# A change to a kernel

A Trainium2 kernel in raw Bass. Each change is traced through the code before it is run; then its result is given, and at the end why.

## The inputs

From the reference program:

~~~python
kernel_name = 'mk_prb_d2_jaxref_r8_598f20'
~~~

The reference program's inputs, by name, type and shape:

~~~text
L0_attn_x: float32 [8, 512, 128]
L0_attn_gamma: float32 [128]
L0_attn_w_qkv: float32 [128, 3072]
L0_attn_w_out: float32 [1024, 128]
L0_attn_pm_k: float32 [16, 16, 64]
L0_attn_pm_v: float32 [16, 16, 64]
L0_ffn_Wg: float32 [8, 128, 128]
L0_ffn_Wu: float32 [8, 128, 128]
L0_ffn_Wd: float32 [8, 128, 128]
L0_ffn_Wr: float32 [128, 8]
L0_ffn_temperature: float32 [1]
L1_attn_w_qkv: float32 [128, 384]
L1_attn_w_out: float32 [128, 128]
L1_ffn_Wg: float32 [128, 8]
L1_ffn_bg: float32 [8]
L1_ffn_W1: float32 [8, 128, 128]
L1_ffn_b1: float32 [8, 128]
L1_ffn_W2: float32 [8, 128, 128]
L1_ffn_b2: float32 [8, 128]
~~~

## The kernel

This version passes the check below. Parts that the changes do not touch are left out, as marked.

~~~python
from contextlib import ExitStack
import math
import numpy as np
import concourse.bass as bass
from concourse import mybir
F32 = mybir.dt.float32
F32R = mybir.dt.float32r
BF16 = mybir.dt.bfloat16
F16 = mybir.dt.float16
ALU = mybir.AluOpType
ACT = mybir.ActivationFunctionType
AX = mybir.AxisListType.X
P = 128
BATCH = 8
S = 512
NT = S // P
H = 16
DH0 = 64
DH1 = P // H
SEG = 64
PM = 16
HH = H // 2
CH = HH // 2
NE = 8
GH = 4
NG = H // GH
VW = 32
NB = 7
MASKED = -1e30
# ... lines 30 to 32 left out
MROW = 96
# ... lines 34 to 46 left out
NMJ, NEJ = len(MAX_JOBS), len(EXP_JOBS)
TILE_ENDS = [max(n for n, job in enumerate(EXP_JOBS) if job[0] == i) for i in range(NT)]
PER = {
    "x_loaded": 16, "residual_loaded": 16, "stats0": 4, "moments0": 4, "scales0": 6, "xn_ready": 4, "h_ready": 4,
    "xT_made": 1, "hT_made": 1, "xT_copied": 1, "hT_copied": 1, "h_splits": 3, "x_splits": 2,
    "z_made": 1, "route0": 37, "route_tanh": 1, "route_exp": 2, "wT_made": 1, "wT_copied": 1,
    "v_made": 8, "v_copied": 8, "q_made": 16, "q_copied": 16, "q16_made": 16,
    "rough_made": 8, "rough_pm_made": 2, "max0": 18, "maxT_made": 2, "maxT_copied": 2, "max_stored": 32, "max_rows": 32,
# ... lines 55 to 68 left out
N1 = NMJ * NG
# ... lines 70 to 73 left out
LOADED = 3
# ... lines 75 to 80 left out
def bank_plan():
    jobs = []
    def expert(e):
        return [(("wb", e), "glu_c", e + 1), (("gate", e), "glu_a", e + 1), (("up", e), "glu_b", e + 1)]
    def q_jobs(a, heads, ahead):
# ... lines 86 to 112 stand in the diff
        if 0 <= slot - S_LAG < N1:
            jobs += [(("scores1", slot - S_LAG), "probs1_made", slot - S_LAG + 1)]
        if 0 <= slot - V_LAG < N1 and (slot - V_LAG) % NEJ == TILE_ENDS[0]:
            jobs += [(("pv1", (slot - V_LAG) // NEJ), "pv1_copied", (slot - V_LAG) // NEJ + 1)]
        jobs += [(("hidden", EXPERT_AT[slot]), "gelu_made", EXPERT_AT[slot] + 1)] if slot in EXPERT_AT else []
        jobs += [("xT", "xT_copied", 1 + PER["xT_copied"])] if slot == TURN_X else []
        jobs += [("z", "route0", 1 + PER["route0"])] if slot == TURN_Z else []
# ... lines 120 to 125 stand in the diff
    for job, sem, count in jobs:
        bank = next(k for k in age if k not in held)
# ... lines 128 to 133 left out
        plan[job] = (bank, last.get(bank))
        last[bank] = (sem, count)
    for job, (bank, before) in plan.items():
# ... lines 137 to 140 left out
PLAN = bank_plan()
START = {"x1_ready": 1, "stored": 1, "y1_turned": 1, "y1_copied": 1}
START.update({sem: PER[sem] for bank, (sem, count) in PLAN.values() if count <= 0})
def build(nc, ins, out):
    plan = PLAN
    with ExitStack() as ctx:
        def sb(name, shape, dt):
            return ctx.enter_context(nc.sbuf_tensor(name, shape, dt))
        sem = {name: ctx.enter_context(nc.semaphore(name)) for name in PER}
# ... lines 150 to 153 left out
        banks = ctx.enter_context(nc.psum_tensor("banks", [P, 8, 512], F32))
        ysum = banks[:, NB, :]
        def bank(job):
            return banks[:, plan[job][0], :]
# ... lines 158 to 167 left out
        gpm16 = sb("gpm16", [P, H * PM], F16)
        pmv = sb("pmv", [P, H // 2, P], F32)
# ... lines 170 to 182 left out
        identb = sb("identb", [P, P], BF16)
        mask0 = sb("mask0", [P, SEG], BF16)
        mask1 = sb("mask1", [P, S], BF16)
        selr = sb("selr", [P, CH, P], F32R)
# ... lines 187 to 189 left out
        QS = sb("QS", [P, LOADED, GH, S], BF16)
        KS = sb("KS", [P, LOADED, GH, S], BF16)
        QS8 = QS[:, 0:2, :, :].rearrange("p a h t -> p (a h) t")
        big = sb("big", [P, 12288], F32)
        q32 = big[:, 0:4096].rearrange("p (h t) -> p h t", h=HH)
        q16 = big[:, 4096:6144].bitcast(F16).rearrange("p (h t) -> p h t", h=HH)
        v = big[:, 6144:8192].rearrange("p (t n) -> p t n", t=NT)
        PT = big[:, 8192:12288].rearrange("p (t h q) -> p t h q", t=NT, h=HH)
# ... lines 198 to 206 left out
        xT = sb("xT", [P, S], F32)
        hT = sb("hT", [P, S], F32)
        xTs = [sb(f"xTs{i}", [P, S], F32R) for i in range(2)]
        hTs = [sb(f"hTs{i}", [P, S], F32R) for i in range(2)]
        hT16 = sb("hT16", [P, S], F16)
# ... lines 212 to 218 left out
        wT = sb("wT", [24, S], BF16)
        mx = sb("mx", [P, 4, NT, HH], F32)
        mp = sb("mp", [P, NT, 2, HH], BF16)
        mT = sb("mT", [2 * HH, S], BF16)
        ppm = sb("ppm", [P, S], F32)
        rds = [sb(f"rds{i}", [P, S], F32R) for i in range(2)]
        spread = sb("spread", [P, 2, S], F32)
        oT = sb("oT", [P, 2, S], F32)
# ... lines 227 to 242 left out
        mrows0 = nc.dram_tensor("mrows0", [2, 2, HH, S], BF16, kind="Internal").ap()
# ... lines 244 to 257 left out
        def _(sp):
            for name in staged:
                sp.dma_start(place[name], ins[name]).then_inc(s_load, 16)
            for name, t in direct.items():
# ... lines 262 to 265 left out
                sp.dma_start(dst, src).then_inc(s_load, 16)
# ... lines 267 to 272 stand in the diff
                sp.wait_ge(sem["x1_ready"], up("x1_ready", 0))
# ... lines 274 to 286 stand in the diff
                                 pq[:, 0, part:part + 1, :].broadcast_to([P, n, S])).then_inc(sem["parts_stored"], 16)
                for parts, first in K_TERMS:
                    sp.wait_ge(sem["rope"], up("rope", 7 + (4, 6, 7)[parts - 1]))
                    sp.dma_start(scratch[1, first:first + parts].rearrange("m p t -> p m t"), pq[:, 1, 0:parts, :]).then_inc(sem["parts_stored"], 16)
                sp.wait_ge(sem["parts_stored"], up("parts_stored", PER["parts_stored"]))
# ... lines 292 to 296 left out
                def rows_group(g):
                    sp.wait_ge(sem["maxT1_copied"], up("maxT1_copied", g + 1))
                    sp.dma_start(mrows1[g].rearrange("j h t -> (j h) t"), mT1[:, g % 2, :]).then_inc(sem[f"max1_stored{g % 2}"], 16)
                    sp.wait_ge(sem[f"max1_stored{g % 2}"], up(f"max1_stored{g % 2}", 16 * (g // 2 + 1)))
                    sp.dma_start(QS[MROW:MROW + 2, g % LOADED, :, :], mrows1[g]).then_inc(sem[f"max1_rows{g % 2}"], 16)
                for g in range(LOADED):
                    load_group(g)
                for g in range(NG):
                    rows_group(g)
# ... lines 306 to 311 stand in the diff
        @block.tensor
        def _(pe):
            pe.wait_ge(s_load, 16 * loads)
            pe.wait_ge(s_set, SETUP_KEYS)
            for h in range(H):
                r, c = DH0 * (h % 2), h // 2
                rows = slice(r, r + DH0)
                mm = pe.matmul(banks[:, 2 * (h % 2) + c // 4, P * (c % 4):P * (c % 4) + P], place["wqT"][rows, P * c:P * c + P],
# ... lines 320 to 333 left out
            def turn(o, src, wait, dt=F32, rows=P):
                o = o if dt == F32 else o.bitcast(BF16)
                for t in range(NT):
                    wait(t)
                    mm = pe.transpose(o[0:rows, P * t:P * (t + 1)], src(t), (ident if dt == F32 else identb[:, :]))
                return mm
            def turn_h(up, claim):
                turn(claim("hT"), lambda t: hn[:, t, :], lambda t: pe.wait_ge(sem["h_ready"], up("h_ready", t + 1)))\
                    .then_inc(sem["hT_made"], 1)
            def queries(up, claim, a, heads):
                pe.wait_ge(sem["h_splits"], up("h_splits", 2))
                for h in heads:
                    o = claim(("q", a, h))
                    three(o, [w[:, HH * a + h, :] for w in aq], [m[:, :] for m in hTs]).then_inc(sem["q_made"], 1)
            def values0(up, claim, a, tiles):
                for t in tiles:
# ... lines 350 to 355 stand in the diff
            def route_product(up, claim):
                z = claim("z")
                pe.wait_ge(sem["xT_copied"], up("xT_copied", 1))
                for t in range(NT):
                    mm = pe.matmul(z[:, NE * t:NE * (t + 1)], xT[:, P * t:P * (t + 1)], wr, start=True, stop=True)
                mm.then_inc(sem["z_made"], 1)
            def turn_weights(up, claim):
                turn(claim("wT"), lambda t: wp[:, t, :], lambda t: pe.wait_ge(sem["route0"], up("route0", PER["route0"])) if t == 0 else None,
                     BF16, rows=24).then_inc(sem["wT_made"], 1)
            def up_first(name, n):
                return START.get(name, 0) + n
            freed = {}
            def claim_first(job):
                before = freed.get(plan[job][0])
# ... lines 370 to 386 stand in the diff
                    return b * PER[name] + START.get(name, 0) + n
                def up_next(name, n):
                    return up(name, n + PER[name])
                def claim(job):
                    before = plan[job][1]
                    pe.wait_ge(sem[before[0]], up(*before))
                    return bank(job)
                def expert0(e):
                    o = claim(("wb", e))
                    pe.wait_ge(sem["wT_copied"], up("wT_copied", 1))
                    pe.matmul(o, selw[:, e, :], wT[:, :], start=True, stop=True).then_inc(sem["wb_made"], 1)
                    o = claim(("gate", e))
                    pe.wait_ge(sem["x_splits"], up("x_splits", 2))
# ... lines 400 to 407 stand in the diff
                        pe.wait_ge(sem["y1_copied"], up("y1_copied", 0))
                    pe.matmul(ysum, wd[:, e, :], glc[:, e % 2, :], start=(e == 0), stop=(e == NE - 1),
                              skip_group_check=True).then_inc(sem["down0_added"], 1)
# ... lines 411 to 414 left out
                def out0(a, c):
# ... lines 416 to 449 stand in the diff
                    pe.matmul(o, gpm[:, P * a:P * (a + 1)], hT[:, :], start=False, stop=True, skip_group_check=True)\
                        .then_inc(sem["pm_scores"], 1)
                    pe.wait_ge(sem["max_rows"], up("max_rows", 16 * (a + 1)))
                    for t in range(NT):
# ... lines 454 to 458 left out
                        for w in range(2):
                            k = P * t + SEG * w
                            mm = pe.matmul(o[SEG * w:SEG * (w + 1), :].rearrange("p (h q) -> p h q", h=HH), hT[:, k:k + SEG],
                                           q32[:, :, k:k + SEG], start=False, stop=True, skip_group_check=True)
# ... lines 463 to 469 stand in the diff
                        pe.matmul(o[32 * j:32 * j + 32, :], epm[:, j, :], ppm[:, :], start=True, stop=False,
                                  skip_group_check=True)
                    for t in range(NT):
                        pe.wait_ge(sem["probs_masked"], up("probs_masked", 8 * a + 2 * t + 2))
                        for h in range(HH):
                            j = h % 4
# ... lines 476 to 503 stand in the diff
                queries(up_next, claim, 0, range(Q_FIRST, HH))
                turn(claim("x1T"), lambda t: xn1[:, t, :], lambda t: pe.wait_ge(sem["xn1_ready"], up("xn1_ready", t + 1)))\
# ... lines 506 to 508 left out
                for t in range(NT):
                    mm = pe.matmul(o[:, NE * t:NE * (t + 1)], xT[:, P * t:P * (t + 1)], wgate, start=True, stop=True)
# ... lines 511 to 529 left out
                        down1(e - 1)
# ... lines 531 to 536 stand in the diff
                    if m % NMJ == 0:
# ... lines 538 to 559 left out
                    mm.then_inc(sem["scores1_made"], 1)
# ... lines 561 to 574 left out
                for slot in range(SLOTS):
# ... lines 576 to 589 left out
                    for g in range(NG):
                        if slot == maxima_slot(g) + 1:
                            turn(claim(("maxT1", g)), lambda t: mp1[:, t, :, :].rearrange("p c h -> p (c h)"),
                                 lambda t: pe.wait_ge(sem["max1_parts"], up("max1_parts", 3 * (g + 1))) if t == 0 else None,
                                 BF16, rows=2 * GH).then_inc(sem["maxT1_made"], 1)
                        if slot == values_slot(g) + 1:
# ... lines 596 to 601 stand in the diff
                values0(up_next, claim, 0, range(2, NT))
                pe.wait_ge(sem["ocT_copied"], up("ocT_copied", 1))
                pe.matmul(ysum, wo1, ocT, start=False, stop=True, skip_group_check=True).then_inc(sem["out1_added"], 1)
# ... lines 605 to 608 left out
        def _(scalar):
            def copy(up, dst, src, made, n, done):
                scalar.wait_ge(sem[made], up(made, n))
                scalar.activation(dst, src, ACT.Copy).then_inc(sem[done], 1)
            def queries(up, a, heads):
                for h in heads:
                    copy(up, q32[:, h, :], bank(("q", a, h)), "q_made", HH * a + h + 1, "q_copied")
            def values0(up, a, tiles):
                for t in tiles:
                    copy(up, v[:, t, :], bank(("v", a, t)), "v_made", NT * a + t + 1, "v_copied")
            def route_tanh(up):
                scalar.wait_ge(sem["route0"], up("route0", 1))
                scalar.activation(rt[:, 1, :, :], rt[:, 0, :, :], ACT.Tanh, scale=0.5).then_inc(sem["route_tanh"], 1)
            def route_exp(up):
                scalar.wait_ge(sem["route0"], up("route0", 5))
# ... lines 624 to 633 left out
            with scalar.Fori(0, BATCH) as b:
                def up(name, n):
                    return b * PER[name] + START.get(name, 0) + n
                def up_next(name, n):
                    return up(name, n + PER[name])
                def tanh0(e):
                    scalar.wait_ge(sem["gate_made"], up("gate_made", e + 1))
                    if e >= 2:
                        scalar.wait_ge(sem["glu_a"], up("glu_a", e - 1))
# ... lines 643 to 659 stand in the diff
                        scalar.wait_ge(sem["scores_made"], up("scores_made", NT * a + t + 1))
                        for w in range(2):
                            rows = slice(SEG * w, SEG * (w + 1))
                            scalar.activation(PT[rows, t, :, SEG * w:SEG * (w + 1)],
                                              bank(("scores", a, t))[rows, :].rearrange("p (h q) -> p h q", h=HH),
# ... lines 665 to 677 stand in the diff
                scalar.wait_ge(sem["v1_filled"], up("v1_filled", 2))
                copy(up, v1[:, :, :, 0:DH1].rearrange("p t h d -> p (t h) d"), bank("v1").rearrange("p (n d) -> p n d", d=DH1),
# ... lines 680 to 697 left out
                        scalar.wait_ge(sem["scores1_made"], up("scores1_made", m + 1))
# ... lines 699 to 759 left out
                def up(name, n):
                    return b * PER[name] + START.get(name, 0) + n
# ... lines 762 to 781 left out
                pool.wait_ge(sem["pv_made"], up("pv_made", 2 * CH))
# ... lines 783 to 799 left out
        def _(dve):
# ... lines 801 to 814 left out
            prepare(dve.tensor_copy(mask0[:, :], place["mask0"]))
            prepare(dve.tensor_copy(mask1[:, :], place["mask1"]))
            prepare(dve.tensor_copy(selr[:, :, :], place["selr"].rearrange("p (a b) -> p a b", a=CH)))
# ... lines 818 to 859 left out
            def step(up, name, ins_):
                count[name] += 1
                ins_.then_inc(sem[name], 1)
                dve.wait_ge(sem[name], up(name, count[name]))
            def moments0(up):
                dve.wait_ge(sem["x_loaded"], up("x_loaded", 16))
                moments(up, 0, xin)
            def norm0(up, stored):
                norm(up, 0, xin, xn, "xn_ready")
                dve.wait_ge(sem["scales0"], up("scales0", 6))
                if stored is not None:
                    dve.wait_ge(sem["stored"], stored)
                for t in range(NT):
                    dve.wait_ge(sem["xn_ready"], up("xn_ready", t + 1))
                    dve.tensor_scalar(hn[:, t, :], xn[:, t, :], sc[:, 5, t:t + 1], None, ALU.mult).then_inc(sem["h_ready"], 1)
            def split_h(up):
                dve.wait_ge(sem["hT_copied"], up("hT_copied", 1))
                split(up, hTs, hT, "h_splits", 1)
                dve.tensor_copy(hT16[:, :], hT[:, :]).then_inc(sem["h_splits"], 1)
            def queries16(up, a, heads):
# ... lines 880 to 885 stand in the diff
            R = [rt[:, i, :, :] for i in range(16)]
# ... lines 887 to 892 left out
                step(up, "route0", dve.tensor_scalar(R[0], bank("z")[:, 0:NT * NE].rearrange("p (t e) -> p t e", t=NT), rtemp, None, ALU.mult))
                step(up, "route0", dve.tensor_scalar(R[2], R[0], LOGIT_LOWER, None, ALU.is_ge))
                step(up, "route0", dve.scalar_tensor_tensor(R[3], R[0], 0.0, R[2], ALU.is_le, ALU.mult))
            def route_distance(up):
                dve.wait_ge(sem["route_tanh"], up("route_tanh", 1))
                step(up, "route0", dve.tensor_scalar(R[7], R[1], 0.5, 0.5 - CENTER, ALU.mult, ALU.add))
                step(up, "route0", dve.scalar_tensor_tensor(R[4], R[7], -1.0, R[7], ALU.mult, ALU.min))
            def route_sum(up):
                dve.wait_ge(sem["route_exp"], up("route_exp", 2))
                step(up, "route0", dve.tensor_tensor(R[8], R[5], R[3], ALU.mult))
                step(up, "route0", dve.reduce_sum(T[0], R[8], AX))
                step(up, "route0", dve.tensor_scalar(T[1], T[0], 1e-8, None, ALU.is_lt))
# ... lines 905 to 907 left out
                step(up, "route0", dve.tensor_tensor(R[9], key, wide(T[2]), ALU.is_equal))
                step(up, "route0", dve.tensor_tensor(R[10], R[9], rank[:, :, :], ALU.mult))
                step(up, "route0", dve.reduce_max(T[3], R[10], AX))
                step(up, "route0", dve.tensor_tensor(pick, R[10], wide(T[3]), ALU.is_equal))
                if k == 0:
                    step(up, "route0", dve.scalar_tensor_tensor(R[12], R[11], -4.0, R[4], ALU.mult, ALU.add))
            def route_fallback(up):
                step(up, "route0", dve.tensor_tensor(R[11], R[11], R[13], ALU.add))
                step(up, "route0", dve.tensor_tensor(R[12], R[6], R[11], ALU.mult))
                step(up, "route0", dve.reduce_sum(T[4], R[12], AX))
                step(up, "route0", dve.tensor_scalar(T[5], T[4], 1e-8, None, ALU.max))
                step(up, "route0", dve.reciprocal(T[6], T[5]))
                step(up, "route0", dve.tensor_tensor(R[13], R[12], wide(T[6]), ALU.mult))
            def route_choose(up):
                step(up, "route0", dve.tensor_tensor(R[14], R[13], R[8], ALU.subtract))
                step(up, "route0", dve.tensor_tensor(R[9], R[14], wide(T[1]), ALU.mult))
                step(up, "route0", dve.tensor_tensor(R[10], R[9], R[8], ALU.add))
                step(up, "route0", dve.reduce_sum(T[7], R[10], AX))
                step(up, "route0", dve.tensor_scalar(T[8], T[7], 1e-8, None, ALU.max))
                step(up, "route0", dve.reciprocal(T[9], T[8]))
                step(up, "route0", dve.tensor_tensor(R[11], R[10], wide(T[9]), ALU.mult))
            def route_parts(up):
                step(up, "route0", dve.tensor_scalar(R[12], R[11], 0.5, None, ALU.mult))
                step(up, "route0", dve.tensor_copy(wp[:, :, 0:NE], R[12]))
                step(up, "route0", dve.tensor_tensor(R[13], R[12], wp[:, :, 0:NE], ALU.subtract))
                step(up, "route0", dve.tensor_copy(wp[:, :, NE:2 * NE], R[13]))
                step(up, "route0", dve.tensor_tensor(wp[:, :, 2 * NE:3 * NE], R[13], wp[:, :, NE:2 * NE], ALU.subtract))
                assert count["route0"] == PER["route0"], count
            def copy_weights(up):
                dve.wait_ge(sem["wT_made"], up("wT_made", 1))
                dve.tensor_copy(wT[:, :], bank("wT").bitcast(BF16)[0:24, 0:S]).then_inc(sem["wT_copied"], 1)
            def up_first(name, n):
                return START.get(name, 0) + n
            moments0(up_first)
# ... lines 942 to 947 stand in the diff
            route_sum(up_first)
            route_nearest(up_first, 0)
# ... lines 950 to 954 left out
            with dve.Fori(0, BATCH) as b:
                def up(name, n):
                    return b * PER[name] + START.get(name, 0) + n
                def up_next(name, n):
                    return up(name, n + PER[name])
                def glu_fn(e):
                    dve.wait_ge(sem["tanh_made"], up("tanh_made", e + 1))
                    if e:
                        dve.wait_ge(sem["glu_c"], up("glu_c", e))
                    dve.scalar_tensor_tensor(glu[:, :], act[:, e % 2, :], 1.0, bank(("gate", e)), ALU.add, ALU.mult).then_inc(sem["glu_a"], 1)
                    dve.wait_ge(sem["up_made"], up("up_made", e + 1))
                    dve.wait_ge(sem["glu_a"], up("glu_a", e + 1))
                    dve.tensor_tensor(glu[:, :], glu[:, :], bank(("up", e)), ALU.mult).then_inc(sem["glu_b"], 1)
                    dve.wait_ge(sem["glu_b"], up("glu_b", e + 1))
# ... lines 969 to 1020 stand in the diff
                    .then_inc(sem["x1_ready"], 1)
# ... lines 1022 to 1038 left out
                for j in range(2):
# ... lines 1040 to 1046 left out
                    step(up, "rope", dve.tensor_tensor(tmp[:, 3, :], tmp[:, 2, :], pq[:, j, 0, :], ALU.subtract))
                    step(up, "rope", dve.tensor_copy(pq[:, j, 1, :], tmp[:, 3, :]))
# ... lines 1049 to 1054 stand in the diff
                    dve.reciprocal(rdn[:, :, :], o[:, :, :, DH1]).then_inc(sem["o1_ready"], 1)
                    dve.wait_ge(sem["o1_ready"], up("o1_ready", 2 * g + 1))
# ... lines 1057 to 1059 left out
                for slot in range(SLOTS):
# ... lines 1061 to 1091 left out
                    if slot == TURN_Z + 8:
                        route_fallback(up_next)
                    if slot == TURN_Z + 11:
# ... lines 1095 to 1100 stand in the diff
                    .then_inc(sem["out_ready"], 1)
SETUP_KEYS = H // 2
SETUP_ALL = SETUP_KEYS + 10 + 2 * 5 + 8 + 3
CLEARED = 6
def kernel(**inputs):
# ... lines 1106 to 1112 left out
    for name, a in arrays.items():
        feed[f"in_{name}"] = a
        ins[name] = nc.dram_tensor(f"in_{name}", a.shape, _mybir.dt.from_np(a.dtype), kind="ExternalInput").ap()
# ... lines 1116 to 1133 left out
    pmv = np.zeros((H // 2, HH, PM, 2, DH0), np.float32)
# ... lines 1135 to 1151 left out
    out["mask0"] = np.tile(np.where(np.arange(SEG)[None, :] > r[:, None] % SEG, MASKED, 0.0), (1, 1)).astype(np.float32)
# ... lines 1153 to 1169 left out
~~~

## The check

Each version is built for the chip and then run in the instruction-level simulator with its race detector on. The run must end, and the outputs must be finite and agree with the reference within bounds. A version can fail by a data race, a semaphore race, a deadlock, NaN or inf, wrong values, a read of memory that it has not written, or a refusal by the build. The simulator fills memory that was never written with NaN and refuses most reads of bytes that still belong to an earlier tile. The race detector takes semaphore waits and drains, with what follows from them, as order. Queue order serves between TensorE's matmuls and transposes, except in the row-tile case below; on another engine it does not order a compute instruction's write after an earlier compute instruction's read, whatever the distance. It also counts as data races, when nothing orders them, two engines on one PSUM bank and 32-partition quadrant, reads included; two matmuls from different row tiles of one tiling mode into one bank and quadrant; and two Pool instructions in which different Q7 cores both read or both write the same 16 partitions, the cores being counted from each operand's start partition. A wait on an engine's compute instruction covers its earlier compute instructions. Most reads of SBUF or PSUM bytes last written under another tensor's name are refused, padding included.

## Change 1, to the kernel above

~~~diff
--- before.py
+++ after.py
@@ -86,27 +86,33 @@
         return [(("q", a, h), "q_copied", HH * a + h + 1 + ahead * PER["q_copied"]) for h in heads]
     def v_jobs(a, tiles, ahead):
         return [(("v", a, t), "v_copied", NT * a + t + 1 + ahead * PER["v_copied"]) for t in tiles]
+    def rough_jobs(a, ahead):
+        return [(("rough_pm", a), "max0", 9 * a + 1 + ahead * PER["max0"])] + \
+               [(("rough", a, t), "max0", 9 * a + 2 + t + ahead * PER["max0"]) for t in range(NT)]
+    def pv_jobs(a, c):
+        return [(("pv", a, c), "oT_made", CH * a + c + 1), (("spread", a, c), "spread_copied", CH * a + c + 1)]
     for a in range(2):
-        jobs += v_jobs(a, range(NT), 0) + q_jobs(a, range(HH), 0) if a else []
-        jobs += [(("rough_pm", a), "max0", 9 * a + 1)]
-        jobs += [(("rough", a, t), "max0", 9 * a + 2 + t) for t in range(NT)]
-        jobs += expert(4 * a)
-        jobs += [(("maxT", a), "maxT_copied", a + 1)]
-        jobs += expert(4 * a + 1)
         jobs += [(("pm_scores", a), "pm_probs", a + 1)]
         jobs += [(("scores", a, t), "probs_made", 8 * a + 2 * t + 2) for t in range(NT)]
         jobs += [("hT", "hT_copied", 1 + PER["hT_copied"])] if a else []
+        jobs += expert(4 * a) + expert(4 * a + 1)
+        jobs += [(("den", a), "rden_made", 3 * a + 1)]
+        jobs += q_jobs(1, range(HH), 0) if a == 0 else []
         jobs += expert(4 * a + 2)
-        jobs += [(("den", a), "rden_made", 3 * a + 1)]
+        jobs += pv_jobs(a, 0)
+        jobs += rough_jobs(1, 0) if a == 0 else []
+        jobs += pv_jobs(a, 1) + pv_jobs(a, 2)
+        jobs += [(("maxT", 1), "maxT_copied", 2)] if a == 0 else []
+        jobs += pv_jobs(a, 3)
         jobs += expert(4 * a + 3)
-        for c in range(CH):
-            jobs += [(("spread", a, c), "spread_copied", 4 * a + c + 1), (("pv", a, c), "oT_made", 4 * a + c + 1)]
+        jobs += v_jobs(1, range(NT), 0) if a == 0 else []
     jobs += q_jobs(0, range(Q_FIRST), 1)
     jobs += [("y0", "x1_ready", 1)]
     jobs += q_jobs(0, range(Q_FIRST, HH), 1)
     jobs += [("x1T", "x1T_copied", 1), ("z1", "route1", 1), ("v1", "v1_copied", 1), ("pick", "route1", 7)]
     jobs += [(("rope", j), "rope", (1, 2, 8, 9)[j]) for j in range(4)]
     jobs += [(("hidden", e), "gelu_made", e + 1) for e in range(NE) if e not in EXPERT_AT.values()]
+    jobs += rough_jobs(0, 1)
     for slot in range(SLOTS):
         if slot < N1:
             jobs += [(("rough1", slot), "max1", slot + 1)]
@@ -120,6 +126,7 @@
         for g in range(NG):
             jobs += [(("maxT1", g), "maxT1_copied", g + 1)] if slot == maxima_slot(g) + 1 else []
             jobs += [(("o1", g), "o1_ready", 2 * g + 2)] if slot == values_slot(g) + 1 else []
+    jobs += [(("maxT", 0), "maxT_copied", 1 + PER["maxT_copied"])]
     jobs += v_jobs(0, range(2), 1) + [("ocT", "ocT_copied", 1)] + v_jobs(0, range(2, NT), 1)
     jobs += [("wT", "wT_copied", 1 + PER["wT_copied"]), ("y1", "out_ready", 1)]
     plan, age, last, held = {}, list(range(NB)), {}, set()
@@ -267,6 +274,12 @@
             for name, n in START.items():
                 sp.sem_inc(sem[name], n)
             sp.dma_start(xin[:, :, :], x_d[0].rearrange("(t p) d -> p t d", p=P)).then_inc(sem["x_loaded"], 16)
+            def rows0(up, a):
+                sp.wait_ge(sem["maxT_copied"], up("maxT_copied", a + 1))
+                sp.dma_start(mrows0[a].rearrange("j h t -> (j h) t"), mT[:, :]).then_inc(sem["max_stored"], 16)
+                sp.wait_ge(sem["max_stored"], up("max_stored", 16 * (a + 1)))
+                sp.dma_start(QS8[MROW:MROW + 2, :, :], mrows0[a]).then_inc(sem["max_rows"], 16)
+            rows0(lambda name, n: START.get(name, 0) + n, 0)
             with sp.Fori(0, BATCH) as b:
                 def up(name, n):
                     return b * PER[name] + START.get(name, 0) + n
@@ -274,13 +287,9 @@
                 sp.dma_start(x[:, :, :], x_d[bass.ds(b, 1), :, :].rearrange("a (t p) d -> p (a t) d", p=P)).then_inc(sem["residual_loaded"], 16)
                 sp.wait_ge(sem["xn_ready"], up("xn_ready", NT))
                 sp.dma_start(xin[:, :, :], x_d[bass.ds(b + 1, 1), :, :].rearrange("a (t p) d -> p (a t) d", p=P)).then_inc(sem["x_loaded"], 16)
-                for a in range(2):
-                    sp.wait_ge(sem["maxT_copied"], up("maxT_copied", a + 1))
-                    if a:
-                        sp.wait_ge(sem["scores_made"], up("scores_made", NT * a))
-                    sp.dma_start(mrows0[a].rearrange("j h t -> (j h) t"), mT[:, :]).then_inc(sem["max_stored"], 16)
-                    sp.wait_ge(sem["max_stored"], up("max_stored", 16 * (a + 1)))
-                    sp.dma_start(QS8[MROW:MROW + 2, :, :], mrows0[a]).then_inc(sem["max_rows"], 16)
+                sp.wait_ge(sem["scores_made"], up("scores_made", NT))
+                sp.nop(nofuse=True)
+                rows0(up, 1)
                 for part, first, n in Q_TERMS:
                     sp.wait_ge(sem["rope"], up("rope", (4, 6, 7)[part]))
                     sp.dma_start(scratch[0, first:first + n].rearrange("m p t -> p m t"),
@@ -306,6 +315,9 @@
                     if g + 2 >= LOADED and g + 2 < NG:
                         sp.wait_ge(sem["scores1_made"], up("scores1_made", NEJ * (g + 3 - LOADED)))
                         load_group(g + 2)
+                sp.wait_ge(sem["scores1_made"], up("scores1_made", N1))
+                sp.nop(nofuse=True)
+                rows0(lambda name, n: up(name, n + PER[name]), 0)
                 sp.wait_ge(sem["out_ready"], up("out_ready", 1))
                 sp.dma_start(out_d[bass.ds(b, 1), :, :].rearrange("a (t p) d -> p (a t) d", p=P), yout[:, :, :]).then_inc(sem["stored"], 16)
             sp.wait_ge(sem["stored"], BATCH * PER["stored"] + START["stored"])
@@ -350,6 +362,30 @@
                     o = claim(("v", a, t))
                     three(o, [m[:, P * t:P * (t + 1)] for m in hTs], [w[:, S * a:S * (a + 1)] for w in wv])\
                         .then_inc(sem["v_made"], 1)
+            def rough0(up, claim, a):
+                o = claim(("rough_pm", a))
+                pe.wait_ge(sem["h_splits"], up("h_splits", 3))
+                for t in range(NT):
+                    mm = pe.matmul(o[:, P * t:P * (t + 1)], hT16[:, P * t:P * (t + 1)],
+                                   gpm16[:, P * a:P * (a + 1)], start=True, stop=True)
+                mm.then_inc(sem["rough_pm_made"], 1)
+                for t in range(NT):
+                    o = claim(("rough", a, t))
+                    pe.matmul(o.rearrange("p (h k) -> p h k", h=HH), identb[:, :],
+                              mask0[:, :].rearrange("p (o k) -> p o k", o=1).broadcast_to([P, HH, SEG]),
+                              start=True, stop=False, skip_group_check=True)
+                    for h in range(HH):
+                        if t == 0:
+                            pe.wait_ge(sem["q16_made"], up("q16_made", HH * a + h + 1))
+                        for w in range(2):
+                            k = P * t + SEG * w
+                            mm = pe.matmul(o[SEG * w:SEG * (w + 1), SEG * h:SEG * (h + 1)], q16[:, h, k:k + SEG],
+                                           hT16[:, k:k + SEG], start=False, stop=(h == HH - 1), skip_group_check=True)
+                    mm.then_inc(sem["rough_made"], 1)
+            def turn_maxima0(up, claim, a):
+                turn(claim(("maxT", a)), lambda t: mp[:, t, :, :].rearrange("p c h -> p (c h)"),
+                     lambda t: pe.wait_ge(sem["max0"], up("max0", 9 * (a + 1))) if t == 0 else None,
+                     BF16, rows=2 * HH).then_inc(sem["maxT_made"], 1)
             def turn_x(up, claim):
                 turn(claim("xT"), lambda t: xn[:, t, :], lambda t: pe.wait_ge(sem["xn_ready"], up("xn_ready", t + 1)))\
                     .then_inc(sem["xT_made"], 1)
@@ -370,17 +406,20 @@
                 if before:
                     pe.wait_ge(sem[before[0]], up_first(*before))
                 name = job if isinstance(job, str) else job[0]
-                freed[plan[job][0]] = {"hT": ("hT_copied", 1), "xT": ("xT_copied", 1), "z": ("route0", 1), "wT": ("wT_copied", 1),
+                freed[plan[job][0]] = {"rough_pm": ("max0", 1), "maxT": ("maxT_copied", 1),
+                                       "rough": ("max0", 2 + job[-1] if name == "rough" else 0), "hT": ("hT_copied", 1), "xT": ("xT_copied", 1), "z": ("route0", 1), "wT": ("wT_copied", 1),
                                        "q": ("q_copied", job[-1] + 1 if name == "q" else 0),
                                        "v": ("v_copied", job[-1] + 1 if name == "v" else 0)}[name]
                 return bank(job)
             turn_h(up_first, claim_first)
             queries(up_first, claim_first, 0, range(HH))
+            rough0(up_first, claim_first, 0)
+            turn_maxima0(up_first, claim_first, 0)
             turn_x(up_first, claim_first)
             route_product(up_first, claim_first)
             values0(up_first, claim_first, 0, range(NT))
             turn_weights(up_first, claim_first)
-            for name, n in (("q_copied", HH), ("v_copied", NT), ("xT_copied", 1), ("wT_copied", 1)):
+            for name, n in (("q_copied", HH), ("v_copied", NT), ("maxT_copied", 1), ("xT_copied", 1), ("wT_copied", 1)):
                 pe.wait_ge(sem[name], up_first(name, n))
             with pe.Fori(0, BATCH) as b:
                 def up(name, n):
@@ -400,8 +439,6 @@
                     three(o, [w[:, e, :] for w in wg], [m[:, :] for m in xTs]).then_inc(sem["gate_made"], 1)
                     o = claim(("up", e))
                     three(o, [w[:, e, :] for w in wu], [m[:, :] for m in xTs]).then_inc(sem["up_made"], 1)
-                    if e:
-                        down0(e - 1)
                 def down0(e):
                     pe.wait_ge(sem["glu_c"], up("glu_c", e + 1))
                     if e == 0:
@@ -416,34 +453,24 @@
                     pe.wait_ge(sem["oT_made"], up("oT_made", CH * a + c + 1))
                     pe.matmul(ysum, wo0[:, CH * a + c, :], oT[:, c % 2, :], start=False, stop=False,
                               skip_group_check=True).then_inc(sem["out0_added"], 1)
+                def weighted_values0(a, c):
+                    o = claim(("pv", a, c))
+                    if c == 0:
+                        pe.wait_ge(sem["v_copied"], up("v_copied", NT * (a + 1)))
+                    pe.matmul(o, pmv[:, CH * a + c, :], ppm[:, :], start=True, stop=False, skip_group_check=True)
+                    for t in range(NT):
+                        for r in range(2):
+                            h = 2 * c + r
+                            mm = pe.matmul(o[DH0 * r:DH0 * (r + 1), P * t:P * (t + 1)], v[:, t, DH0 * h:DH0 * (h + 1)],
+                                           PT[:, t, h, :], start=False, stop=True, skip_group_check=True)
+                    mm.then_inc(sem["pv_made"], 1)
+                    o = claim(("spread", a, c))
+                    if c == 0:
+                        pe.wait_ge(sem["rden_made"], up("rden_made", 3 * (a + 1)))
+                    pe.matmul(o, selr[:, c, :], rds[0][:, :], start=True, stop=False, skip_group_check=True)
+                    pe.matmul(o, selr[:, c, :], rds[1][:, :], start=False, stop=True, skip_group_check=True)\
+                        .then_inc(sem["spread_made"], 1)
                 for a in range(2):
-                    if a:
-                        values0(up, claim, a, range(NT))
-                        queries(up, claim, a, range(HH))
-                    o = claim(("rough_pm", a))
-                    pe.wait_ge(sem["h_splits"], up("h_splits", 3))
-                    for t in range(NT):
-                        mm = pe.matmul(o[:, P * t:P * (t + 1)], hT16[:, P * t:P * (t + 1)],
-                                       gpm16[:, P * a:P * (a + 1)], start=True, stop=True)
-                    mm.then_inc(sem["rough_pm_made"], 1)
-                    for t in range(NT):
-                        o = claim(("rough", a, t))
-                        pe.matmul(o.rearrange("p (h k) -> p h k", h=HH), identb[:, :],
-                                  mask0[:, :].rearrange("p (o k) -> p o k", o=1).broadcast_to([P, HH, SEG]),
-                                  start=True, stop=False, skip_group_check=True)
-                        for h in range(HH):
-                            if t == 0:
-                                pe.wait_ge(sem["q16_made"], up("q16_made", HH * a + h + 1))
-                            for w in range(2):
-                                k = P * t + SEG * w
-                                mm = pe.matmul(o[SEG * w:SEG * (w + 1), SEG * h:SEG * (h + 1)], q16[:, h, k:k + SEG],
-                                               hT16[:, k:k + SEG], start=False, stop=(h == HH - 1), skip_group_check=True)
-                        mm.then_inc(sem["rough_made"], 1)
-                    expert0(4 * a)
-                    turn(claim(("maxT", a)), lambda t: mp[:, t, :, :].rearrange("p c h -> p (c h)"),
-                         lambda t: pe.wait_ge(sem["max0"], up("max0", 9 * (a + 1))) if t == 0 else None,
-                         BF16, rows=2 * HH).then_inc(sem["maxT_made"], 1)
-                    expert0(4 * a + 1)
                     o = claim(("pm_scores", a))
                     pe.wait_ge(sem["maxT_copied"], up("maxT_copied", a + 1))
                     pe.matmul(o, selpm[:, :], mT[:, :], start=True, stop=False, skip_group_check=True)
@@ -463,7 +490,8 @@
                         mm.then_inc(sem["scores_made"], 1)
                     if a:
                         turn_h(up_next, claim)
-                    expert0(4 * a + 2)
+                    expert0(4 * a)
+                    expert0(4 * a + 1)
                     o = claim(("den", a))
                     pe.wait_ge(sem["pm_probs"], up("pm_probs", a + 1))
                     for j in range(4):
@@ -476,28 +504,28 @@
                             mm = pe.matmul(o[32 * j:32 * j + 32, P * t:P * (t + 1)], esel[:, h // 4, :], PT[:, t, h, :],
                                            start=False, stop=(h >= 4), skip_group_check=True)
                     mm.then_inc(sem["den_made"], 1)
+                    down0(4 * a)
+                    if a == 0:
+                        queries(up, claim, 1, range(HH))
+                    expert0(4 * a + 2)
+                    down0(4 * a + 1)
+                    weighted_values0(a, 0)
+                    if a == 0:
+                        rough0(up, claim, 1)
+                    weighted_values0(a, 1)
+                    out0(a, 0)
+                    weighted_values0(a, 2)
+                    out0(a, 1)
+                    if a == 0:
+                        turn_maxima0(up, claim, 1)
+                    down0(4 * a + 2)
+                    weighted_values0(a, 3)
+                    out0(a, 2)
                     expert0(4 * a + 3)
-                    for c in range(CH):
-                        o = claim(("spread", a, c))
-                        if c == 0:
-                            pe.wait_ge(sem["rden_made"], up("rden_made", 3 * (a + 1)))
-                        pe.matmul(o, selr[:, c, :], rds[0][:, :], start=True, stop=False, skip_group_check=True)
-                        pe.matmul(o, selr[:, c, :], rds[1][:, :], start=False, stop=True, skip_group_check=True)\
-                            .then_inc(sem["spread_made"], 1)
-                        o = claim(("pv", a, c))
-                        if c == 0:
-                            pe.wait_ge(sem["v_copied"], up("v_copied", NT * (a + 1)))
-                        pe.matmul(o, pmv[:, CH * a + c, :], ppm[:, :], start=True, stop=False, skip_group_check=True)
-                        for t in range(NT):
-                            for r in range(2):
-                                h = 2 * c + r
-                                mm = pe.matmul(o[DH0 * r:DH0 * (r + 1), P * t:P * (t + 1)], v[:, t, DH0 * h:DH0 * (h + 1)],
-                                               PT[:, t, h, :], start=False, stop=True, skip_group_check=True)
-                        mm.then_inc(sem["pv_made"], 1)
-                        if c:
-                            out0(a, c - 1)
-                    out0(a, CH - 1)
-                down0(NE - 1)
+                    out0(a, 3)
+                    if a == 0:
+                        values0(up, claim, 1, range(NT))
+                    down0(4 * a + 3)
                 queries(up_next, claim, 0, range(Q_FIRST))
                 turn(claim("y0"), lambda t: yT[:, P * t:P * (t + 1)],
                      lambda t: pe.wait_ge(sem["y0_copied"], up("y0_copied", 1)) if t == 0 else None).then_inc(sem["y0_turned"], 1)
@@ -531,6 +559,7 @@
                 for e in range(NE):
                     if e not in EXPERT_AT.values():
                         hidden(e)
+                rough0(up_next, claim, 0)
                 def rough_job(m):
                     g, (t, h0, k, w) = m // NMJ, MAX_JOBS[m % NMJ]
                     o = claim(("rough1", m))
@@ -596,6 +625,7 @@
                             turn(claim(("o1", g)), lambda t: ov[:, g % 2, P * t:P * (t + 1)],
                                  lambda t: pe.wait_ge(sem["pv1_copied"], up("pv1_copied", g + 1)) if t == 0 else None)\
                                 .then_inc(sem["o1_turned"], 1)
+                turn_maxima0(up_next, claim, 0)
                 values0(up_next, claim, 0, range(2))
                 turn(claim("ocT"), lambda t: o1v[:, t, :, :].rearrange("p h d -> p (h d)"),
                      lambda t: pe.wait_ge(sem["o1_ready"], up("o1_ready", 2 * NG)) if t == 0 else None).then_inc(sem["ocT_made"], 1)
@@ -643,17 +673,13 @@
                     if e == 0:
                         scalar.wait_ge(sem["y1_turned"], up("y1_turned", 0))
                     scalar.activation(act[:, e % 2, :], bank(("gate", e)), ACT.Tanh, scale=0.5).then_inc(sem["tanh_made"], 1)
+                def spread0(a, c):
+                    n = CH * a + c
+                    if n >= 2:
+                        scalar.wait_ge(sem["oT_made"], up("oT_made", n - 1))
+                    copy(up, spread[:, c % 2, :], bank(("spread", a, c)), "spread_made", n + 1, "spread_copied")
                 for a in range(2):
-                    if a:
-                        scalar.wait_ge(sem["pv_made"], up("pv_made", CH))
-                        values0(up, a, range(NT))
-                        scalar.wait_ge(sem["scores_made"], up("scores_made", NT))
-                        queries(up, a, range(HH))
-                    tanh0(4 * a)
-                    tanh0(4 * a + 1)
                     scalar.wait_ge(sem["pm_scores"], up("pm_scores", a + 1))
-                    if a:
-                        scalar.wait_ge(sem["pv_made"], up("pv_made", CH))
                     scalar.activation(ppm[:, :], bank(("pm_scores", a)), ACT.Exp).then_inc(sem["pm_probs"], 1)
                     scalar.wait_ge(sem["pt_zeroed"], up("pt_zeroed", 2))
                     for t in range(NT):
@@ -665,13 +691,17 @@
                                               ACT.Exp).then_inc(sem["probs_made"], 1)
                     if a:
                         copy(up_next, hT[:, :], bank("hT"), "hT_made", 1, "hT_copied")
+                    tanh0(4 * a)
+                    tanh0(4 * a + 1)
+                    if a == 0:
+                        queries(up, 1, range(HH))
                     tanh0(4 * a + 2)
+                    for c in range(CH):
+                        spread0(a, c)
                     tanh0(4 * a + 3)
-                    for c in range(CH):
-                        n = CH * a + c
-                        if n >= 2:
-                            scalar.wait_ge(sem["oT_made"], up("oT_made", n - 1))
-                        copy(up, spread[:, c % 2, :], bank(("spread", a, c)), "spread_made", n + 1, "spread_copied")
+                    if a == 0:
+                        scalar.wait_ge(sem["pv_made"], up("pv_made", CH))
+                        values0(up, 1, range(NT))
                 copy(up, yT, ysum, "down0_added", NE, "y0_copied")
                 queries(up_next, 0, range(HH))
                 copy(up, xT[:, :], bank("x1T"), "x1T_made", 1, "x1T_copied")
@@ -880,6 +910,23 @@
                 for h in heads:
                     dve.wait_ge(sem["q_copied"], up("q_copied", HH * a + h + 1))
                     dve.tensor_copy(q16[:, h, :], q32[:, h, :]).then_inc(sem["q16_made"], 1)
+            def maxima0(up, a):
+                dve.wait_ge(sem["rough_pm_made"], up("rough_pm_made", a + 1))
+                count["max0"] = 9 * a
+                step(up, "max0", dve.reduce_max(mx[:, 0, :, :], bank(("rough_pm", a)).rearrange("p (t h k) -> p t h k", t=NT, h=HH), AX))
+                for t in range(NT):
+                    dve.wait_ge(sem["rough_made"], up("rough_made", NT * a + t + 1))
+                    count["max0"] += 1
+                    dve.reduce_max(mx[:, 1, t, :], bank(("rough", a, t)).rearrange("p (h k) -> p h k", h=HH), AX).then_inc(sem["max0"], 1)
+                dve.wait_ge(sem["max0"], up("max0", count["max0"]))
+                step(up, "max0", dve.tensor_tensor(mx[:, 2, :, :], mx[:, 0, :, :], mx[:, 1, :, :], ALU.max))
+                step(up, "max0", dve.tensor_copy(mp[:, :, 0, :], mx[:, 2, :, :]))
+                step(up, "max0", dve.tensor_tensor(mx[:, 3, :, :], mx[:, 2, :, :], mp[:, :, 0, :], ALU.subtract))
+                step(up, "max0", dve.tensor_copy(mp[:, :, 1, :], mx[:, 3, :, :]))
+                assert count["max0"] == 9 * (a + 1)
+            def turned_maxima0(up, a):
+                dve.wait_ge(sem["maxT_made"], up("maxT_made", a + 1))
+                dve.tensor_copy(mT[:, :], bank(("maxT", a)).bitcast(BF16)[0:2 * HH, 0:S]).then_inc(sem["maxT_copied"], 1)
             def split_x(up):
                 dve.wait_ge(sem["xT_copied"], up("xT_copied", 1))
                 split(up, xTs, xT, "x_splits", 1)
@@ -942,6 +989,8 @@
             norm0(up_first, None)
             split_h(up_first)
             queries16(up_first, 0, range(HH))
+            maxima0(up_first, 0)
+            turned_maxima0(up_first, 0)
             split_x(up_first)
             route_zone(up_first)
             route_distance(up_first)
@@ -969,52 +1018,43 @@
                     if e >= 2:
                         dve.wait_ge(sem["down0_added"], up("down0_added", e - 1))
                     dve.tensor_tensor(glc[:, e % 2, :], glu[:, :], bank(("wb", e)), ALU.mult).then_inc(sem["glu_c"], 1)
+                def normalize0(a, c):
+                    n = CH * a + c
+                    dve.wait_ge(sem["pv_made"], up("pv_made", n + 1))
+                    dve.wait_ge(sem["spread_copied"], up("spread_copied", n + 1))
+                    if n >= 2:
+                        dve.wait_ge(sem["out0_added"], up("out0_added", n - 1))
+                    dve.tensor_tensor(oT[:, c % 2, :], bank(("pv", a, c)), spread[:, c % 2, :], ALU.mult).then_inc(sem["oT_made"], 1)
+                moments0(up_next)
                 for a in range(2):
-                    if a:
-                        dve.wait_ge(sem["rough_made"], up("rough_made", NT))
-                        queries16(up, a, range(HH))
-                    dve.wait_ge(sem["rough_pm_made"], up("rough_pm_made", a + 1))
-                    count["max0"] = 9 * a
-                    step(up, "max0", dve.reduce_max(mx[:, 0, :, :], bank(("rough_pm", a)).rearrange("p (t h k) -> p t h k", t=NT, h=HH), AX))
-                    for t in range(NT):
-                        dve.wait_ge(sem["rough_made"], up("rough_made", NT * a + t + 1))
-                        count["max0"] += 1
-                        dve.reduce_max(mx[:, 1, t, :], bank(("rough", a, t)).rearrange("p (h k) -> p h k", h=HH), AX).then_inc(sem["max0"], 1)
-                    dve.wait_ge(sem["max0"], up("max0", count["max0"]))
-                    step(up, "max0", dve.tensor_tensor(mx[:, 2, :, :], mx[:, 0, :, :], mx[:, 1, :, :], ALU.max))
-                    step(up, "max0", dve.tensor_copy(mp[:, :, 0, :], mx[:, 2, :, :]))
-                    step(up, "max0", dve.tensor_tensor(mx[:, 3, :, :], mx[:, 2, :, :], mp[:, :, 0, :], ALU.subtract))
-                    step(up, "max0", dve.tensor_copy(mp[:, :, 1, :], mx[:, 3, :, :]))
-                    assert count["max0"] == 9 * (a + 1)
-                    if a:
-                        norm0(up_next, up("stored", 0))
-                    dve.wait_ge(sem["maxT_made"], up("maxT_made", a + 1))
-                    if a:
-                        dve.wait_ge(sem["max_stored"], up("max_stored", 16))
-                        dve.wait_ge(sem["pm_scores"], up("pm_scores", 1))
-                    dve.tensor_copy(mT[:, :], bank(("maxT", a)).bitcast(BF16)[0:2 * HH, 0:S]).then_inc(sem["maxT_copied"], 1)
-                    for e in (4 * a, 4 * a + 1, 4 * a + 2):
-                        glu_fn(e)
+                    glu_fn(4 * a)
+                    glu_fn(4 * a + 1)
                     dve.wait_ge(sem["den_made"], up("den_made", a + 1))
                     if a:
                         dve.wait_ge(sem["spread_made"], up("spread_made", CH))
-                    dve.wait_ge(sem["glu_c"], up("glu_c", 4 * a + 3))
+                    dve.wait_ge(sem["glu_c"], up("glu_c", 4 * a + 2))
                     count["rden_made"] = 3 * a
                     step(up, "rden_made", dve.reciprocal(rd[:, :], bank(("den", a))))
                     step(up, "rden_made", dve.tensor_copy(rds[0][:, :], rd[:, :]))
                     step(up, "rden_made", dve.tensor_tensor(rds[1][:, :], rd[:, :], rds[0][:, :].bitcast(F32), ALU.subtract))
-                    if a:
+                    if a == 0:
+                        queries16(up, 1, range(HH))
+                    glu_fn(4 * a + 2)
+                    normalize0(a, 0)
+                    if a == 0:
+                        maxima0(up, 1)
+                    normalize0(a, 1)
+                    normalize0(a, 2)
+                    if a == 0:
+                        dve.wait_ge(sem["max_stored"], up("max_stored", 16))
+                        dve.wait_ge(sem["pm_scores"], up("pm_scores", 1))
+                        turned_maxima0(up, 1)
+                    normalize0(a, 3)
+                    if a == 0:
+                        norm0(up_next, up("stored", 0))
+                    else:
                         split_h(up_next)
                     glu_fn(4 * a + 3)
-                    for c in range(CH):
-                        n = CH * a + c
-                        dve.wait_ge(sem["pv_made"], up("pv_made", n + 1))
-                        dve.wait_ge(sem["spread_copied"], up("spread_copied", n + 1))
-                        if n >= 2:
-                            dve.wait_ge(sem["out0_added"], up("out0_added", n - 1))
-                        dve.tensor_tensor(oT[:, c % 2, :], bank(("pv", a, c)), spread[:, c % 2, :], ALU.mult).then_inc(sem["oT_made"], 1)
-                    if a == 0:
-                        moments0(up_next)
                 dve.wait_ge(sem["y0_turned"], up("y0_turned", 1))
                 dve.wait_ge(sem["residual_loaded"], up("residual_loaded", 16))
                 dve.tensor_tensor(x1[:, :, :], x[:, :, :], bank("y0").rearrange("p (t d) -> p t d", t=NT), ALU.add)\
@@ -1049,6 +1089,7 @@
                     step(up, "rope", dve.tensor_tensor(pq[:, j, 2, :], tmp[:, 3, :], pq[:, j, 1, :], ALU.subtract))
                 dve.wait_ge(sem["rough_made"], up("rough_made", 2 * NT))
                 queries16(up_next, 0, range(HH))
+                maxima0(up_next, 0)
                 def normalize(g):
                     dve.wait_ge(sem["o1_turned"], up("o1_turned", g + 1))
                     o = bank(("o1", g)).rearrange("p (t h c) -> p t h c", t=NT, h=GH)
@@ -1095,6 +1136,7 @@
                         route_choose(up_next)
                     if slot == TURN_Z + 12:
                         route_parts(up_next)
+                turned_maxima0(up_next, 0)
                 copy_weights(up_next)
                 dve.wait_ge(sem["y1_turned"], up("y1_turned", 1))
                 dve.tensor_tensor(yout[:, :, :], x1[:, :, :], bank("y1").rearrange("p (t d) -> p t d", t=NT), ALU.add)\
~~~

### Trace

1. Hunks in order.
- `bank_plan`: `rough_jobs`, `pv_jobs`; expert, den, pv, spread, q, v, maxT reordered; half 0's rough and maxT jobs move one batch ahead.
- SP: `rows0` in a prologue, for half 1, and for the next half 0 (mT, mrows0, QS8; max_stored, max_rows).
- PE: helpers `rough0` and `turn_maxima0`, `freed` entries, prologue calls, `down0` taken out of `expert0`, `weighted_values0`, a new half loop, next-batch calls.
- ACT: `spread0`; queries and values of half 1 moved, two waits removed.
- DVE: `maxima0`, `turned_maxima0`, `normalize0`; `moments0`, `norm0`, `split_h` moved; next-batch calls.

2. Does the plan order equal the PE claim order? Half 0 plan: pm_scores, scores 0..3, experts 0 and 1, den, q 0..7, expert 2, pv0, spread0, rough_pm, rough 0..3, pv1, spread1, pv2, spread2, maxT 1, pv3, spread3, expert 3, v 0..3. PE claims these in that order; `out0` and `down0` claim nothing. Half 1 has hT after scores, and its pv jobs run unbroken before expert 7. Later, rough 0 stands after the hidden jobs, and maxT 0 after the slots and before v 0..1, on both sides.

3. Can the seven banks deadlock in half 0? Taking least-recently-used order with no bank held (the holding lines are left out), q0 reuses wb0 (`glu_c` 1), q3 reuses wb1 (`glu_c` 2), and q6 reuses den (`rden_made` 1). DVE runs glu 0, glu 1, then den; PE has issued `den_made` before q0. `down0(0)` needs `glu_c` 1 and the earlier `y1_copied`. Then rough 1 reuses wb2 (`glu_c` 3), which DVE gives before `normalize0(0,0)`. pv1 reuses pv0 (`oT_made` 1), given before `maxima0(up, 1)`. pv2 reuses rough_pm (`max0` 10), and maxT reuses rough 1 (`max0` 12). No cycle arises.

4. Can the engines wait on each other in the pv stretch? DVE `normalize0(0,2)` needs `out0_added` 1; PE `out0(0,0)` needs `oT_made` 1 and comes first. `turned_maxima0` needs PE past `out0(0,1)`, which needs `oT_made` 2, already produced. ACT `spread0(0,3)` needs `oT_made` 2. PE expert 3 follows `out0(0,2)`, needing `oT_made` 3, before DVE's maxT turn. ACT reaches tanh 3 after four spreads. DVE runs `norm0`, then glu 3; PE issues v before `down0(3)`, so ACT and DVE proceed. Half 1: pv2 reuses wb6 (`glu_c` 7), given by glu 6 before the normalizations. `hT_made` needs the next `h_ready`, made in half 0. The visible waits close.

5. Do max counts meet their frames? The prologue adds 9 to `max0`. In batch 0, half 1 takes it to 18, and next half 0 to 27. `maxima0(up_next, 0)` resets the Python count to 0 and waits at 18+1..18+9. The planned count `2+t+18` names the same values. A middle batch b=4 begins at START+72+9, so its half 1 ends at START+90. `maxT_copied` goes 1, 2, 3; `rough_made` 4, 8, 12; `q16_made` 8, 16, 24. Each pairs with `up`.

6. q32 and q16: are removed waits needed? ACT `queries(up, 1)` overwrites q32. ACT has waited `scores_made` 1..4 in the exp loop, covering PE readers. DVE's q32 reads reach ACT through `q16_made`, PE `rough0`, then scores. DVE `queries16(up, 1)` overwrites q16 after the earlier `maxima0` waited all four half-0 `rough_made` values. PE scores of half 1 reach copied q32 through `q16_made` 16 in `rough0`.

7. v, ppm, PT: ACT now waits `pv_made` CH before `values0(up, 1)` and before the half-1 exps in its stream. That wait covers all half-0 pv matmuls reading v, ppm and PT, den's included. The removed second wait on `pv_made` is therefore covered.

8. hT, hTs, hT16: `split_h(up_next)` now stands after `normalize0(1,3)`, which waits `pv_made` 8. PE issued values of half 1 before that, so its hTs reads are finished; hT16's half-1 rough reads are earlier still. The ACT copy into hT follows `scores_made` 8. Next `rough0` waits `h_splits` 3, covering new hT16.

9. mT and mp: next half 0 writes mT with no direct wait on the store DMA. The chain is SP waiting `max_stored` 32, issuing rows, PE waiting `max_rows` 32, scores, `den_made`, DVE. That orders it and the pm_scores reader. For half 1 the explicit waits on `max_stored` 16 and `pm_scores` 1 remain. mp was read by turns whose `maxT_made` DVE waited on.

10. QS8: can the early rows overwrite layer-1 rows still being read? QS8 shares QS groups 0 and 1. SP waits `scores1_made` N1 before `rows0`, covering all scores and, through PE waits, row DMAs. Half 1 waits `scores_made` 4. The mrows0 slices alternate, and earlier readers finished through `max_rows`. The Trainium skill's DMA page warns against two DMAs in flight sharing a semaphore: here `max_stored` is waited in full each time, and the prior `max_rows` DMA is complete before another. The last batch's row DMA has no visible final wait; it has no later memory user, and no clear is printed.

11. Prologue: claim_first frees rough at `max0` 2+t and maxT at 1. PE runs hT, q, rough, maxT, x; DVE runs split_h, q16, maxima, turned maxima, split_x. SP's added waits block neither. The final PE wait on `maxT_copied` covers its bank. `rows0` precedes the loop but follows the START increments.

12. ysum: `down0(0)` starts the group and `down0(7)` still comes last, after `out0(1,3)`. oT slots wait `out0_added` n-1; glc slots wait `down0_added` e-1. The PSUM rule that a fresh start clears written bits is respected, since only the first down product starts.

13. Moved DVE scratch: `moments0` waits x_loaded, whose SP load needs only earlier `xn_ready`. `norm0` keeps `stored`; xn and hn readers finished last batch. The rd wait becomes `glu_c` 4a+2, exactly the last glu before it; rd's reads are waited through `step` before glu 4a+2. Lines defining hn, rd and moments storage are left out, so aliasing with half-0 data cannot be examined.

14. No printed access fails. The riskiest is SP writing next-batch rows into QS8; `sp.wait_ge(sem["scores1_made"], up("scores1_made", N1))` closes it. The forecast is a pass, with left-out aliasing and the final unwaited DMA as residual risks.

Verdict before the run: it passes the check (chance of passing: 80 in 100).

### Result

The version failed with a semaphore race.

~~~text
SemaphoreRace: The program ends on core 0 but no engine of the core is ordered after these semaphore increments. Wait for each on core 0 before the program ends (a plain Pool drain also waits for Pool's own DMAs):
  semaphore $130 max_rows: SP (I-208) (incremented it to 272)
~~~

## Trying a fix

Step 10 names the last batch's row DMA without a final wait. It raises `max_rows` ($130) to 16 + 8 * 32 = 272, and no next batch's PE waits for it. SP must wait for that total before the end, beside its `stored` wait.

~~~diff
--- before.py
+++ after.py
@@ -322,4 +322,5 @@
                 sp.dma_start(out_d[bass.ds(b, 1), :, :].rearrange("a (t p) d -> p (a t) d", p=P), yout[:, :, :]).then_inc(sem["stored"], 16)
             sp.wait_ge(sem["stored"], BATCH * PER["stored"] + START["stored"])
+            sp.wait_ge(sem["max_rows"], BATCH * PER["max_rows"] + 16)
         @block.tensor
         def _(pe):
~~~

The prologue adds 16 and each of eight batches adds 32, so the wait asks for exactly 272, the number in the message, and orders SP after the last increment. It cannot stall, since that DMA was issued before it and needs nothing later. No bank, count or buffer changes. The remaining risk is wrong values that the end-of-program report hid; the message names only `max_rows`, so a pass is likely. Chance of passing: 91 in 100.

The patched version passed the check.

The pass confirms that one more SP wait, for 8 * 32 + 16 = 272, was all this check lacked; the patched version was not run on a chip. It cures the fault: the last row DMA completes before the program ends. It gives up nothing of the change except that the end now waits for rows nobody reads. `max_stored` needs no like mend, since `rows0` itself waits for each store.

## Why change 1 failed

The deciding rule, that some engine must be ordered after every DMA's semaphore increment before the program ends, comes from the message. Before the change, half 1 of batch 7 made the last increment, and PE waited for exactly that count, 256, before its scores. The early `rows0` call prepares a ninth batch whose scores never come.

Whether a chip is harmed is unclear. The rows are read by nobody afterwards, but a DMA may still be writing SBUF and a semaphore when the program ends. Not run.

The trace in hindsight. Step 10 went wrong after reaching the exact place: "The last batch's row DMA has no visible final wait; it has no later memory user, and no clear is printed." It took an increment without a later wait to be harmless if its bytes are unused. The printed code pointed otherwise: SP closes with `sp.wait_ge(sem["stored"], BATCH * PER["stored"] + START["stored"])`, a wait that protects no later access in the program. Step 14 then called the missing wait a residual risk beside a pass.

Step 10's "the prior `max_rows` DMA is complete before another" rests on PE's waits for `max_rows` and SP's later waits on `scores_made` (before half 1) or `scores1_made` (before the next half 0); it holds for each DMA that another follows but says nothing of the last.

Step 13's "whose SP load needs only earlier `xn_ready`" is too narrow: in SP's queue that load also stands behind `sp.wait_ge(sem["x1_ready"], up("x1_ready", 0))` and SP's earlier waits. These count work done before this batch's `moments0`, so no deadlock follows.

To carry over. When a change adds DMA work or moves it, as one iteration ahead here, compute each DMA semaphore's final total and compare it with the largest value any engine waits for. A last increment above it fails this check even when nobody reads the data, unless something else orders an engine after it, as a plain Pool drain does for Pool's own DMAs.
